# A change to a kernel

A Trainium2 kernel in raw Bass. Each change is traced through the code before it is run; then its result is given, and at the end why.

## The inputs

From the reference program:

~~~python
kernel_name = 'mk_xattn_seq_d2_seqx_r4_999e5a'
~~~

The reference program's inputs, by name, type and shape:

~~~text
x: float32 [1, 2048, 256]
ctx_768: float32 [1, 1601, 192]
L0_xattn_W_proj: float32 [192, 256]
L0_xattn_b_proj: float32 [256]
L0_xattn_g_state: float32 [256]
L0_xattn_beta_state: float32 [256]
L0_xattn_g_input: float32 [256]
L0_xattn_beta_input: float32 [256]
L0_xattn_g_out: float32 [256]
L0_xattn_beta_out: float32 [256]
L0_xattn_W_u: float32 [512, 256]
L0_xattn_b_u: float32 [256]
L0_xattn_W_r: float32 [512, 256]
L0_xattn_b_r: float32 [256]
L0_xattn_W_n: float32 [512, 256]
L0_xattn_b_n: float32 [256]
L1_xattn_ln1_g: float32 [256]
L1_xattn_ln1_b: float32 [256]
L1_xattn_ln2_g: float32 [256]
L1_xattn_ln2_b: float32 [256]
L1_xattn_ln3_g: float32 [256]
L1_xattn_ln3_b: float32 [256]
L1_xattn_sa_wq: float32 [256, 256]
L1_xattn_sa_bq: float32 [256]
L1_xattn_sa_wk: float32 [256, 256]
L1_xattn_sa_bk: float32 [256]
L1_xattn_sa_wv: float32 [256, 256]
L1_xattn_sa_bv: float32 [256]
L1_xattn_sa_wo: float32 [256, 256]
L1_xattn_sa_bo: float32 [256]
L1_xattn_ca_wq: float32 [256, 256]
L1_xattn_ca_bq: float32 [256]
L1_xattn_ca_wk: float32 [256, 192]
L1_xattn_ca_bk: float32 [256]
L1_xattn_ca_wv: float32 [256, 192]
L1_xattn_ca_bv: float32 [256]
L1_xattn_ca_wo: float32 [256, 256]
L1_xattn_ca_bo: float32 [256]
L1_xattn_mlp_w1: float32 [1024, 256]
L1_xattn_mlp_b1: float32 [1024]
L1_xattn_mlp_w2: float32 [256, 1024]
L1_xattn_mlp_b2: float32 [256]
~~~

## The kernel

This version passes the check below. Parts that the changes do not touch are left out, as marked.

~~~python
from contextlib import ExitStack
import numpy as np
import concourse.bass as bass
from concourse import mybir
F32 = mybir.dt.float32
F32R = mybir.dt.float32r
I32 = mybir.dt.int32
ALU = mybir.AluOpType
ACT = mybir.ActivationFunctionType
AX = mybir.AxisListType.X
P = 128
T = 2048
# ... lines 13 to 15 left out
TILES = T // P
CHUNK = 512
CHUNKS = T // CHUNK
TPC = CHUNK // P
LT = -(-L // P)
LLAST = L - (LT - 1) * P
HEADS, HD = 16, 16
GROUPS = 4
GH = HEADS // GROUPS
GP = GROUPS // 2
HID = 4 * D
SCALE = HD ** -0.5
SCALE0 = D ** -0.5
EPS = 1e-5
NPART = 2
ROWS = 3 * HD
SROW = ROWS
NROW = ROWS + NPART
HALF = 64
LPAD = L + 3
CW = CTX + 1
SUM = CTX - P
LAG = 2
RING = 4
QBLOCK = (0, 0, 1)
KBLOCK = (0, 1, 0)
HP = HEADS // 2
QLOADS = 2 * len(QBLOCK)
QSLOADS = QLOADS + 2
KLOADS = 2 * len(KBLOCK)
BOUND = 32.0 / SCALE
AMGM = 64.0
COLS = ["L0_xattn_g_state", "L0_xattn_beta_state", "L0_xattn_g_input",
        "L0_xattn_beta_input", "L0_xattn_b_r", "L1_xattn_ln1_g", "L1_xattn_ln1_b",
        "L1_xattn_ln2_g", "L1_xattn_ln2_b", "L1_xattn_ln3_g", "L1_xattn_ln3_b",
        "L1_xattn_sa_bq", "L1_xattn_sa_bk", "L1_xattn_ca_bq", "L1_xattn_ca_bk",
        "L1_xattn_mlp_b1"]
ROWS0 = ["L0_xattn_b_u", "L0_xattn_b_n", "L0_xattn_g_out", "L0_xattn_beta_out"]
ROWS1 = ["L1_xattn_sa_bv", "L1_xattn_sa_bo", "L1_xattn_ca_bo", "L1_xattn_mlp_b2"]
NCOL = 2 * (len(COLS) - 1) + HID // P
# ... lines 56 to 67 stand in the diff
END_TILES = TPC // 2
END_HIDDEN = (0, 1, 6, 7)
END_TURN = 4
END_OUT = (2, 3, 4, 5)
END_EARLY = 6
class Map:
    def __init__(self, nc, start, end):
        self.nc, self.at, self.end = nc, start, end
    def region(self, nbytes):
        off = self.at
        self.at += -(-nbytes // 32) * 32
        assert self.at <= self.end, (self.at, self.end)
        return off
    def put(self, name, shape, dt, off):
        return self.nc.alloc_sbuf_tensor_at(name, shape, dt, offset=off)
    def new(self, name, shape, dt):
        return self.put(name, shape, dt, self.region(int(np.prod(shape[1:])) * 4))
class Chain:
    def __init__(self, eng, sem):
        self.eng, self.sem, self.base, self.n = eng, sem, 0, 0
    def __call__(self, ins):
        self.n += 1
        ins.then_inc(self.sem, 1)
        self.eng.wait_ge(self.sem, self.base + self.n)
def wait(eng, s, value):
    if not isinstance(value, int) or value > 0:
        eng.wait_ge(s, value)
def pieces(keys):
    return [(n, min(CHUNK, keys - n)) for n in range(0, keys, CHUNK)]
def program(nc, d, out):
    ctx = ExitStack()
    with ctx:
        build(nc, ctx, d, out)
def build(nc, ctx, d, out):
    def sem(name):
        return ctx.enter_context(nc.semaphore(name))
    m = Map(nc, -(-nc.sbuf_base // 32) * 32, nc.sbuf_usable_end)
    ident = m.new("ident", [P, P], F32)
    spread = m.new("spread", [P, P], F32)
    headsum = m.new("headsum", [P, 2, HEADS], F32)
    headR = m.new("headR", [P, 2, HEADS], F32)
    cols = m.new("cols", [P, NCOL + 2], F32)
    rows1 = m.new("rows1", [P, len(ROWS1), D], F32)
    X = m.new("X", [P, TILES, D], F32)
    small = m.new("small", [P, 288], F32)
    flag = m.new("flag", [1, 3], I32)
    oKST = m.region(HP * T * 4)
    oV = m.region(TILES * HEADS * 32 * 4)
    oQST = m.region(HP * CHUNK * 4)
    oP = m.region(4 * 2 * CHUNK * 4)
    oON = m.region(GROUPS * CHUNK * 4 + 2 * CHUNK * 4)
    oREC = m.region(CHUNK * 4)
    oWOP = m.region(GROUPS * D * 4)
    oXH = m.region(TPC * D * 4 + 2 * CHUNK * 4)
    Rp = m.new("Rp", [HEADS, NPART, CHUNK], F32)
    oW1 = m.region(2 * HID * 4)
    oSCR = m.region(8 * CHUNK * 4)
    stack = m.put("stack", [P, HP * T], F32, oKST)
    KST = [stack[:, 0:HP * n].rearrange("p (h n) -> p h n", h=HP) for n in (T, LPAD)]
    V = m.put("V", [P, TILES, HEADS, 32], F32, oV)
    QST = m.put("QST", [P, HP, CHUNK], F32, oQST)
    PX = m.put("PX", [P, 4, 2, CHUNK], F32, oP)
    ONF = m.put("ONF", [P, GP, CHUNK], F32, oON)
    SUMS = m.put("SUMS", [P, CHUNK], F32, oON + GP * CHUNK * 4)
    OT = m.put("OT", [P, 2, CHUNK], F32, oON + GROUPS * CHUNK * 4)
    REC = m.put("REC", [P, CHUNK], F32, oREC)
    WOP = m.put("WOP", [P, GP, D], F32, oWOP)
    XH = m.put("XH", [P, TPC, D], F32, oXH)
    HC = m.put("HC", [P, 2, CHUNK], F32, oXH + TPC * D * 4)
    W1 = m.put("W1", [P, 2, HID], F32, oW1)
    W2 = m.put("W2", [P, HID // P, D], F32, oKST + -(-HP * LPAD * 4 // 32) * 32)
    HIDT = m.put("HIDT", [P, HID // P, CHUNK], F32, oSCR)
    s = Map(nc, oSCR, m.at)
    SQ = s.new("SQ", [P, 2, CHUNK], F32)
    PARTS = s.new("PARTS", [P, 2, NPART, CHUNK], F32)
    R = s.new("R", [HEADS, CHUNK], F32)
# ... lines 144 to 149 stand in the diff
    SAW = m.put("SAW", [P, 3, 2, D], F32, oXH)
    s = Map(nc, oKST, oV)
    ctxT = s.new("ctxT", [P, 2, LPAD], F32)
    WQ = s.new("WQ", [P, 2, D], F32)
    s = Map(nc, oKST + 2 * T * 4, oV)
    CHI = s.new("CHI", [P, 2, LPAD], F32)
    CLO = s.new("CLO", [P, 2, LPAD], F32)
    CN = s.new("CN", [P, LT, 2 * CW], F32)
    WN = s.new("WN", [P, 2, D + 1], F32)
    QP = [m.put("QP0", [P, 4, CHUNK], F32, oP + 4 * CHUNK * 4), m.put("QP1", [P, 4, CHUNK], F32, oKST)]
    OC = m.put("OC", [P, 2, CHUNK], F32, oKST + 4 * CHUNK * 4)
    assert 6 * CHUNK <= 2 * LPAD
    PH = m.put("PH", [P, RING, CHUNK], F32, oV + T * 8)
    PL = m.put("PL", [P, RING, CHUNK], F32, oV + T * 8 + RING * CHUNK * 4)
    PEXP = m.put("PEXP", [P, RING, CHUNK], F32, oV + T * 8 + RING * CHUNK * 4)
    CAKV = m.put("CAKV", [P, 2, 2, D], F32, oP)
    CABV = m.put("CABV", [P, D], F32, oP + 4 * D * 4)
    s = Map(nc, oQST, oQST + 7 * CHUNK * 4)
    CF = s.new("CF", [P, 2, 4, P], F32)
    XT = s.new("XT", [P, 2, CHUNK], F32)
    RPS = s.new("RPS", [P, 2, P], F32)
    TR = s.new("TR", [P, 2, P], F32)
    rows0 = s.new("rows0", [P, len(ROWS0), D], F32)
    W0 = m.put("W0", [P, 3, 4, D], F32, oON)
    CN32 = m.put("CN32", [P, LT, CW], F32, oON)
    XH1 = m.put("XH1", [P, 2, D], F32, oXH + 6 * D * 4)
    XHS = m.put("XHS", [P, 2, 2, D], F32, oXH + 8 * D * 4)
    UZ = m.put("UZ", [P, D], F32, oREC)
    CZ = m.put("CZ", [P, D], F32, oREC + D * 4)
    CD = m.put("CD", [P, D], F32, oWOP)
    E1 = m.put("E1", [P, D], F32, oWOP + D * 4)
    E2 = m.put("E2", [P, D], F32, oWOP + 2 * D * 4)
    TU = m.put("TU", [P, D], F32, oWOP + 3 * D * 4)
    PS = ctx.enter_context(nc.psum_tensor("PS", [P, 8, CHUNK], F32))
    flat = PS[:, :, :].rearrange("p b n -> p (b n)")
    qd = [nc.dram_tensor(f"q_parts_{a}", [NPART, D, T], F32, kind="Internal").ap() for a in range(2)]
    kd = [nc.dram_tensor(f"k_parts_{a}", [NPART, D, (T, L)[a]], F32, kind="Internal").ap() for a in range(2)]
    sd = [nc.dram_tensor(f"shift_{a}", [NPART, HEADS, T], F32, kind="Internal").ap() for a in range(2)]
    od = nc.dram_tensor("ones_rows", [NPART, HP * T], F32, kind="Internal").ap()
    vd = nc.dram_tensor("v_cross", [P, LT * HEADS * 32], F32, kind="Internal").ap()
    def col(name, c=0):
        i = 2 * COLS.index(name) + c
        return cols[:, i:i + 1]
    def row(name):
        if name in ROWS0:
            return rows0[:, ROWS0.index(name), :]
        return rows1[:, ROWS1.index(name), :]
    BRH, NEGM, RS0, STAT, AG, NVAR, NA, NB, NY, NI = 0, 2, 8, 10, 40, 50, 54, 58, 62, 66
    KM, KMT, NCF, QM, QMT, TB, FM, MX = 70, 80, 82, 84, 92, 94, 97, 128
    AGX, NYX, MXP, NMX = 192, 224, 256, 272
    def sm(o, n=1, p=P):
        return small[0:p, o:o + n]
    names = """const_loaded x_loaded w0_loaded cn_loaded xt_loaded pads_cleared x_normed w0_halved
        cakv_loaded cols_loaded rows1_loaded
        saw_loaded w1_loaded w2_loaded v_cleared half_bias dve_chain dve_stepped
        pool_stepped ctx_unit ctx_taken_dve ctx_hi ctx_lo parts_ready parts_stored0 parts_stored1
        k_parts_stored0 k_parts_stored1 squares norms norms_taken shift_ready shift_stored
        v_cross_stored
        l0_q l0_q_hi l0_q_lo l0_max l0_max_taken l0_negmax l0_rows l0_shift
        l0_scores l0_exp l0_lo l0_pv l0_oc l0_routed l0_hat l0_hatT l0_concat
        l0_gates l0_rtanh l0_ubiased l0_rps l0_candps l0_candz l0_cand l0_x1
        ln1_hat ln1_T ln1_taken qkv_unit v_unit_taken out_stored end_stored""".split()
    S = {n: sem(n) for n in names}
    CTX_PARTS = ((0, 2 * CHUNK), (2 * CHUNK, L - 2 * CHUNK))
    s_ctx = [sem(f"ctx_loaded{i}") for i in range(len(CTX_PARTS))]
    per = """scores exp pv heads paired decided sums sums_taken normed y y_taken hat hT hc unit unit_taken gelu mlp
        mlp_taken out_ready flag_row flag wop""".split()
    A = [{n: sem(f"{('self', 'cross')[a]}_{n}") for n in per} for a in range(2)]
    maxima = "q scores max rows split stored chain".split()
    G = [{n: sem(f"{f}_exact_{n}") for n in maxima} for f in ("self", "cross", "last")]
    DECIDES = ((0, 0, CHUNKS), (1, 0, CHUNKS - 1), (1, CHUNKS - 1, 1))
    s_kst = [[sem(f"k_stack0_0_{n}") for n in range(CHUNKS)] + [sem(f"k_stack0_{g}") for g in range(1, GROUPS)],
             [sem(f"k_stack1_{g}") for g in range(GROUPS)]]
    s_vst = [sem(f"v_cross_loaded{g}") for g in range(GP)]
# ... lines 224 to 229 stand in the diff
    pcs = pieces(L)
    MAXES = TPC * len(pcs)
    FIRST_MAX = [(tt, p) for half in range(2) for tt in range(TPC) for p in (2 * half, 2 * half + 1)]
    START = [("v", n) for n in range(6)]
    for n in range(6, LT):
        START += [("max", 2 * (n - 6)), ("max", 2 * (n - 6) + 1), ("v", n)]
    START += [("max", n) for n in range(2 * (LT - 6), MAXES)]
    CONTEXT_KEYS = {1: [("k", 0)], 2: [("k", 1)], 4: [("norm", 0), ("k", 2)], 5: [("k", 3)],
                    7: [("norm", 1), ("k", 4)], 8: [("k", 5)], 10: [("norm", 2), ("k", 6)], 11: [("k", 7)],
                    12: [("norm", 3)]}
    CONTEXT_ORDER = [e for n in sorted(CONTEXT_KEYS) for e in CONTEXT_KEYS[n]]
    def context_bank(e):
        return 6 + CONTEXT_ORDER.index(e) % 2
    stage3, taken3, done3 = [], [], []
    for n in range(CHUNKS):
        vs = [("v", kt, 0, 0) for kt in range(n * TPC, (n + 1) * TPC)]
        ks, qs = ([(kind, n * CHUNK, CHUNK, mm) for mm in range(2)] for kind in "kq")
        norms = [("norm", CHUNKS + 2 * n + i, CHUNK, 0) for i in range(2)]
        stage3.append([(10 * n + i,) + e for i, e in
                       enumerate(ks + vs[:2] + qs[:1] + norms[:1] + qs[1:] + vs[2:] + norms[1:])])
    counts = {"squares": 6 * CHUNKS - 4 * CHUNKS, "v_unit_taken": 0, "norms_taken": CHUNKS}
    for e in sum(stage3, []):
        name = {"v": "v_unit_taken", "norm": "norms_taken"}.get(e[1], "squares")
        counts[name] += 1
        taken3.append((S[name], counts[name]))
        done3.append((done3[-1] if done3 else 0) + (e[1] != "norm"))
    DENSE = {10: 0, 22: 3}
    FIRST, SECOND = stage3[1], stage3[2]
    EARLY = {16: FIRST[0:4], 17: FIRST[8:10], 21: SECOND[8:10]}
    LATE = {16: FIRST[4:8], 19: SECOND[0:4], 20: SECOND[4:8]}
    SLOTS = TILES + TPC + 3
    STEPS = CHUNKS * LT
    def qkv_bank(u):
        return (0, 1, 2, 3)[u % 4] if u < 10 else (0, 1, 4, 5)[u % 4]
    def tile_at(k, behind):
        return k - behind if 0 <= k - behind < TILES else None
# ... lines 266 to 273 left out
    def max_share(k):
# ... lines 275 to 277 left out
        first = (k // TPC + 1) * TPC * len(pcs)
        return [first + m for m in ((0, 1, 2, 3, 4, 5), (6, 7, 8, 9, 10, 11), (12, 13, 14, 15))[j - 1]]
# ... lines 280 to 285 left out
    def wait_parts_stored(eng, n, kind=""):
        for mm in range(2):
            eng.wait_ge(S[f"{kind}parts_stored{mm}"], 16 * n)
    def events(a, first):
        NK = NKS[a]
        ev = {t: [] for t in range(GROUPS * NK)}
# ... lines 292 to 297 left out
        o, rest = (a, REST[a]) if not first else (0, LAST_REST)
        for g in range(GROUPS):
            if g or not first:
# ... lines 301 to 303 left out
        if a == 1 or not first:
# ... lines 305 to 308 left out
            ev[HAT_STEP[a]].append((o, "hat", 0, 0, True))
# ... lines 310 to 314 left out
    def _(sp):
# ... lines 316 to 332 left out
        for half in range(2):
# ... lines 334 to 368 left out
        def load_key_quarter(n):
            wait_parts_stored(sp, n + 1, "k_")
# ... lines 371 to 374 left out
        sp.wait_ge(S["l0_routed"], TILES)
# ... lines 376 to 379 left out
        for a in range(2):
            steps = GROUPS * NKS[a]
# ... lines 382 to 394 left out
            if a == 0:
                sp.wait_ge(S["l0_x1"], TILES)
# ... lines 397 to 403 left out
                for g in range(1, GROUPS):
# ... lines 405 to 407 left out
                for g in range(2, GROUPS):
                    load_q(0, g, s_qst[0][g])
                    load_shift(0, g, s_qst[0][g])
            else:
# ... lines 412 to 414 left out
                for g in range(GROUPS):
                    last = (CHUNKS - 1) * GROUPS * NKS[0] + (g + 1) * NKS[0]
                    sp.wait_ge(A[0]["scores"], 2 * last)
                    if g == GROUPS - 1:
                        sp.wait_ge(A[1]["decided"], 1)
# ... lines 420 to 424 left out
                            sp.dma_start(KST[1][at_:at_ + HD, 2 * g:2 * g + 2, 0:L], rows[odd]) \
                                .then_inc(s_kst[1][g], 16)
                    load_q(0, g, s_qst[1][g])
                    load_shift(0, g, s_qst[1][g])
                    if g % 2:
                        sp.wait_ge(A[0]["pv"], last)
                        sp.dma_start(V[:, 0:LT, (g - 1) * GH:(g + 1) * GH, :],
                                     vd.rearrange("p (k h e) -> p k h e", k=LT, h=HEADS)
                                     [:, :, (g - 1) * GH:(g + 1) * GH, :]).then_inc(s_vst[g // 2], 16)
            def general(f):
                _, c0, n = DECIDES[f]
                sp.wait_ge(A[a]["flag"], decision(f)[2])
                bounded = sp.value_load(flag[0:1, f:f + 1], min_val=0, max_val=1)
                def one(c):
                    for g in range(GROUPS):
                        if g:
                            sp.wait_ge(G[f]["max"], (c * GROUPS + g) * GH * TPC)
                        load_q(c0 + c, g, G[f]["q"])
                    sp.wait_ge(G[f]["split"], c + 1)
                    sp.dma_start(sd[a][:, :, bass.ds((c0 + c) * CHUNK, CHUNK)].rearrange("r h n -> h r n"), Rp[:]) \
                        .then_inc(G[f]["stored"], 16)
                with sp.If(bounded < 1):
                    wait_parts_stored(sp, (1 + a) * CHUNKS + c0 + n)
                    sp.wait_ge(S["shift_stored"], 16 * (a * CHUNKS + c0 + n))
                    if f == 2:
                        sp.wait_ge(A[a]["scores"], 2 * steps)
                        one(0)
                    else:
                        for g in range(GROUPS):
                            sp.wait_ge(s_qst[a][g], 16 * QSLOADS)
                        with sp.Fori(0, n) as c:
                            one(c)
                    sp.wait_ge(G[f]["stored"], 16 * n)
                    if f < 2:
                        for g in range(GROUPS):
                            load_q(0, g, G[f]["q"])
                            load_shift(0, g, G[f]["q"])
# ... lines 462 to 470 stand in the diff
                general(2)
            wait_parts_stored(sp, (2 + a) * CHUNKS)
            sp.wait_ge(S["shift_stored"], 16 * CHUNKS * (a + 1))
            for c in range(1, CHUNKS):
                for g in range(GROUPS):
                    sp.wait_ge(A[a]["scores"], ((c - 1) * steps + (g + 1) * NKS[a]) * 2)
                    load_q(c, g, s_qst[a][g])
                    load_shift(c, g, s_qst[a][g])
        for i in range(TILES - TPC, TILES):
            sp.wait_ge(A[1]["out_ready"], i + 1)
            sp.dma_start(out[i * P:(i + 1) * P, :], XH[:, i % TPC, :]).then_inc(S["end_stored"], 16)
        sp.wait_ge(S["end_stored"], 16 * TPC)
    @block.gpsimd
    def _(gp):
        gp.memset(ctxT[:, :, L:LPAD], 0.0).then_inc(S["pads_cleared"], 1)
        gp.wait_ge(S["pads_cleared"], 1)
        gp.memset(ONES[SUM:SUM + 1, :], 1.0).then_inc(S["pads_cleared"], 1)
        gp.wait_ge(S["pads_cleared"], 2)
        gp.memset(CAKV[HALF:P, 1, 1, :], 0.0).then_inc(S["pads_cleared"], 1)
        gp.wait_ge(S["pads_cleared"], 3)
        gp.memset(V[:], 1.0).then_inc(S["v_cleared"], 1)
        def store_parts(u, dst, n, w, mm, place=None):
            buffer, stored, _ = part_buffer(u if place is None else place)
            gp.wait_ge(S["parts_ready"], u + 1)
            gp.sem_inc(S["pool_stepped"], 1)
            gp.dma_start(dst[:, mm * P:(mm + 1) * P, bass.ds(n, w)].rearrange("r p n -> p r n"),
                         buffer[:, :, 0:w]).then_inc(stored, 16)
        def store_shift(i, a, n):
            gp.wait_ge(S["shift_ready"], i + 1)
            gp.sem_inc(S["pool_stepped"], 1)
            gp.dma_start(sd[a][:, :, bass.ds(n, CHUNK)].rearrange("r h n -> h r n"), Rp[:]) \
                .then_inc(S["shift_stored"], 16)
        gp.wait_ge(S["ctx_taken_dve"], LT)
        gp.dma_start(vd, V[:, 0:LT].rearrange("p k h e -> p (k h e)")).then_inc(S["v_cross_stored"], 16)
        for i, (n, w) in enumerate(pieces(L)):
            for mm in range(2):
                store_parts(CK + 2 * i + mm, kd[1], n, w, mm)
        gp.wait_ge(S["w0_loaded"], 80)
        gp.tensor_scalar(W0[:, 2, 0:2, :], W0[:, 2, 0:2, :], 0.5, None, ALU.mult).then_inc(S["w0_halved"], 1)
        for i in range(CHUNKS):
            if i == 1:
                gp.wait_ge(S["l0_pv"], STEPS)
                gp.memset(V[:, TILES // 2:TILES], 1.0).then_inc(S["v_cleared"], 1)
# ... lines 514 to 522 left out
        with gp.Fori(0, CHUNKS - 1) as c:
            for tt in range(TPC):
                gp.wait_ge(A[1]["out_ready"], c * TPC + tt + 1)
# ... lines 526 to 528 left out
        gp.wait_ge(S["out_stored"], 16 * (TILES - TPC))
    @block.scalar
    def _(act):
        def split(u, bank, w, mm, bias):
            wait(act, S["parts_ready"], u - 1)
            buffer, stored, before = part_buffer(u)
            wait(act, stored, 16 * before)
            wait(act, S["norms"], u // 2)
# ... lines 537 to 583 left out
        def h_taken(i):
            if i >= 2 * TPC:
                act.wait_ge(S["qkv_unit"], done3[10 * (i // TPC - 2) + 9])
            act.wait_ge(S["ln1_T"], i + 1)
# ... lines 588 to 597 left out
        def exps(n):
            kr = key_rows(1, n % LT)
# ... lines 600 to 602 left out
            wait(act, S["l0_pv"], n + 1 - RING)
            act.activation(PH[0:kr, n % RING, :].bitcast(F32R), PS[0:kr, n % 2, :], ACT.Exp, scale=SCALE0)
            act.activation(PEXP[0:kr, n % RING, :], PS[0:kr, n % 2, :], ACT.Exp, scale=SCALE0) \
                .then_inc(S["l0_exp"], 1)
        def routed_out(b):
            act.wait_ge(S["l0_pv"], LT * (b + 1))
            wait(act, S["l0_routed"], TPC * b)
            act.copy(OC[:, 0, :], PS[:, 4, :])
            act.copy(OC[0:SUM + 1, 1, :], PS[0:SUM + 1, 5, :]).then_inc(S["l0_oc"], 1)
        def reset(i):
            act.wait_ge(S["l0_gates"], i + 1)
            wait(act, S["l0_rps"], i)
# ... lines 615 to 636 left out
        def slot(k):
# ... lines 638 to 640 left out
            if b >= CHUNKS:
                if k == TILES:
# ... lines 643 to 668 left out
            if j == 0 and b + 1 < CHUNKS:
                q_hi(b + 1, 1)
            piece(n + 2)
            if g is not None:
                update(g)
            if j == 0:
                piece(n + 3)
                if g is not None:
                    candidate(g)
                if k >= TPC - 1:
                    state_hat(tile_at(k, 3))
                if r is not None:
                    concat(r)
            else:
                if j == TPC - 1 and b + 1 < CHUNKS:
                    shift_row(b + 1)
                state_hat(tile_at(k, 3))
                if r is not None:
                    concat(r)
                if g is not None:
                    candidate(g)
            if h is not None:
                h_taken(h)
        for k in range(SLOTS):
            slot(k)
            if k in DENSE:
                qkv(stage3[DENSE[k]])
        for a in range(2):
            NK, at = NKS[a], A[a]
            steps = GROUPS * NK
            def gelu(q):
                act.wait_ge(at["unit_taken"], HID // P * (q + 1))
                act.activation(HIDT[:], HIDT[:], ACT.Gelu).then_inc(at["gelu"], 1)
            def chunk(c, first):
                for t in range(steps):
                    kr = key_rows(a, t % NK)
                    for half in range(2):
# ... lines 706 to 716 stand in the diff
            chunk(0, True)
            for c in range(1, CHUNKS):
                chunk(c, False)
            if a == 1:
                q = CHUNKS - 1
                units = HID // P
                def end_scaled(half):
                    for i in range(2):
                        act.wait_ge(at["hT"], 2 * (q + half) + i + 1)
                        act.activation(HC[:, i, half * END:(half + 1) * END],
                                       PS[:, END_TURN + i, half * END:(half + 1) * END], ACT.Identity,
                                       scale=col("L1_xattn_ln3_g", i), bias=col("L1_xattn_ln3_b", i)) \
                            .then_inc(at["hc"], 1)
                end_scaled(0)
                act.wait_ge(at["mlp"], q * TPC)
                for n in range(2 * units):
                    half, i = n // units, n % units
                    if n == END_EARLY:
                        end_scaled(1)
                    act.wait_ge(at["unit"], units * q + n + 1)
                    act.activation(HIDT[:, i, half * END:(half + 1) * END],
                                   PS[:, END_HIDDEN[n % len(END_HIDDEN)], 0:END], ACT.Gelu,
                                   bias=col("L1_xattn_mlp_b1", i)).then_inc(at["unit_taken"], 1)
    @block.tensor
    def _(pe):
        def norm(i, w, bank, halves=range(2)):
            pe.wait_ge(S["squares"], 2 * (i + 1))
            for mm in halves:
                ins = pe.matmul(PS[0:HEADS, bank, 0:w + w % 2], headR[:, mm, :].bitcast(F32R),
                                SQ[:, mm, 0:w + w % 2].bitcast(F32R), start=(mm == 0), stop=(mm == 1))
            if 1 in halves:
                ins.then_inc(S["norms"], 1)
        held = {}
        def take(bank, *released):
            if bank in held:
                pe.wait_ge(*held[bank])
            held[bank] = released
# ... lines 754 to 782 left out
        def context_value(kt):
# ... lines 784 to 789 left out
            kr = key_rows(1, kt)
            for c in range(2):
                ins = pe.matmul(PS[0:kr, kt % 4, 0:D], ctxT[:, c, kt * P:kt * P + kr], CAKV[:, 1, c, :],
# ... lines 793 to 821 left out
        def h_transposed(i):
# ... lines 823 to 826 left out
            ins.then_inc(S["ln1_T"], 1)
# ... lines 828 to 844 left out
        def l0_scores(n):
            b, kt = divmod(n, LT)
            kr, q = key_rows(1, kt), QP[b % 2]
            keys = slice(kt * P, kt * P + kr)
# ... lines 849 to 854 left out
            out_ = PS[0:kr, n % 2, :]
# ... lines 856 to 862 left out
        def l0_pv(n):
# ... lines 864 to 868 left out
            kr, first, last = key_rows(1, kt), kt == 0, kt == LT - 1
            pe.wait_ge(S["l0_lo"], n + 1)
            if first:
                for bank in (4, 5):
                    take(bank, S["l0_oc"], b + 1)
            hi, lo = PH[0:kr, n % RING, :].bitcast(F32R), PL[0:kr, n % RING, :].bitcast(F32R)
            for bank, f, w in ((4, 0, P), (5, P, SUM + 1)):
                c_hi, c_lo = (CN[0:kr, kt, o + f:o + f + w].bitcast(F32R) for o in (0, CW))
                pe.matmul(PS[0:w, bank, :], c_hi, hi, start=first, stop=False)
# ... lines 878 to 880 left out
        def route(i):
# ... lines 882 to 886 left out
            wait(pe, S["l0_hat"], i)
# ... lines 888 to 897 left out
        def gates(i):
            pe.wait_ge(S["l0_concat"], i + 1)
            wait(pe, S["l0_candz"], i)
# ... lines 901 to 915 left out
        def slot(k):
# ... lines 917 to 919 left out
            if b >= CHUNKS:
                if k == TILES:
# ... lines 922 to 990 left out
        for k in range(SLOTS):
            slot(k)
# ... lines 993 to 996 left out
        pe.wait_ge(S["squares"], CQ)
        pe.wait_ge(S["v_unit_taken"], TILES)
        pe.wait_ge(S["norms_taken"], 3 * CHUNKS)
        for a in range(2):
            NK, at = NKS[a], A[a]
            steps = GROUPS * NK
            def decide(f):
                row_ready = decision(f)[0]
                pe.wait_ge(A[DECIDES[f][0]]["flag_row"], row_ready)
                pe.matmul(PS[0:1, 7, 0:HEADS], sm(TB + f, 1, HEADS), ident[0:HEADS, 0:HEADS], start=True,
                          stop=True).then_inc(A[DECIDES[f][0]]["flag_row"], 1)
            def wait_k_stack(i):
                ones = 2 if a == 0 and i in (0, CHUNKS, CHUNKS + 1, CHUNKS + 2) else 0
                pe.wait_ge(s_kst[a][i], 16 * (KLOADS + ones))
            def general(f):
                n_chunks = DECIDES[f][2]
                pe.wait_ge(at["flag"], decision(f)[2])
                bounded = pe.value_load(flag[0:1, f:f + 1], min_val=0, max_val=1)
                def one(c):
                    for g in range(GROUPS):
                        pe.wait_ge(G[f]["q"], 16 * QLOADS * (c * GROUPS + g + 1))
                        for j in range(GH):
                            for tt in range(TPC):
                                if g or j or tt:
                                    pe.wait_ge(G[f]["max"], (c * GROUPS + g) * GH * TPC + j * TPC + tt)
                                lo, pair = (j % 2) * HALF, 2 * g + j // 2
                                for b, (n, w) in enumerate(pieces(KEYS[a])):
                                    w += w % 2
                                    ins = pe.matmul(PS[:, b, 0:w],
                                                    QST[lo:lo + ROWS, pair, tt * P:(tt + 1) * P].bitcast(F32R),
                                                    KST[a][lo:lo + ROWS, pair, n:n + w].bitcast(F32R),
                                                    start=True, stop=True)
                                ins.then_inc(G[f]["scores"], 1)
                    pe.wait_ge(G[f]["max"], (c + 1) * GROUPS * GH * TPC)
                    for tt in range(TPC):
                        ins = pe.matmul(PS[0:HEADS, 4, tt * P:(tt + 1) * P], sm(MX + tt * HEADS, HEADS),
                                        ident[:], start=True, stop=True)
# ... lines 1034 to 1039 stand in the diff
                    if f == 2:
                        pe.wait_ge(at["exp"], 2 * steps)
                        one(0)
                    else:
                        with pe.Fori(0, n_chunks) as c:
                            one(c)
                    pe.wait_ge(G[f]["split"], n_chunks)
                    if f < 2:
                        pe.wait_ge(G[f]["q"], 16 * GROUPS * (QLOADS * n_chunks + QSLOADS))
                if f == 1:
                    pe.sem_inc(at["decided"], 1)
            decide(a)
            general(a)
            def scores(c, n, first):
                h = c * steps * 2 + n
                t, half = n // 2, n % 2
                g, kt = t // NK, t % NK
                kr = key_rows(a, kt)
                if first and half == 0:
                    if a == 0 and g == 0 and kt % TPC == 0:
                        wait_k_stack(kt // TPC)
                    if a == 0 and g > 0 and kt == 0:
                        wait_k_stack(CHUNKS + g - 1)
                    if a == 1 and kt == 0:
# ... lines 1064 to 1076 stand in the diff
            def pv(c, t):
                g, kt = t // NK, t % NK
                kr = key_rows(a, kt)
                pe.wait_ge(at["exp"], (c * steps + t) * 2 + 2)
                if a == 1 and kt == 0 and c == 0:
                    pe.wait_ge(s_vst[g // 2], 16)
                if kt == 0:
                    wait(pe, at["heads"], c * GROUPS + g)
                    if a == 1 and c == 0 and g == 0:
# ... lines 1086 to 1092 stand in the diff
                q = c - 1
                s_, value = {"sums": (at["sums_taken"], c * GP + i // 2), "y": (at["y_taken"], q * TPC + i + 1),
                             "h": (at["hc"], 2 * q + i + 1), "u": (at["unit_taken"], 2 * q + i + 1),
                             "n": (S["norms_taken"], 3 * CHUNKS + q + 1),
                             "m": (at["unit_taken"], HID // P * q + i + 1),
                             "o": (at["mlp_taken"], q * TPC + i + 1),
                             "flag": (A[1]["flag"], decision(2)[2])}[kind]
                pe.wait_ge(s_, value)
            def sums(c, g, at=at):
                pe.wait_ge(at["paired"], c * GP + g // 2)
                pe.matmul(PS[:, 7, :], spread[:], SUMS[:], start=True, stop=True).then_inc(at["sums"], 1)
            def piece(kind, i, q, part, at=at):
                first, last = part == 0, part == PARTS_OF[kind] - 1
                def share(n):
                    w = n // PARTS_OF[kind]
                    return range(part * w, (part + 1) * w)
                if kind == "y":
                    if i == 0 and first:
                        pe.wait_ge(at["normed"], (q + 1) * GP)
                        pe.wait_ge(at["wop"], 16)
                    for g in share(GP):
                        ins = pe.matmul(PS[:, 7, 0:D], ONF[:, g, i * P:(i + 1) * P], WOP[:, g, :],
                                        start=(g == 0), stop=(g == GP - 1))
                    if last:
                        ins.then_inc(at["y"], 1)
                if kind == "h":
                    pe.wait_ge(at["hat"], q + 1)
                    for tt in range(TPC):
                        ins = pe.transpose(PS[:, 7, tt * P:(tt + 1) * P],
                                           XH[:, tt, i * P:(i + 1) * P], ident[:])
                    ins.then_inc(at["hT"], 1)
                if kind in ("u", "m"):
                    if first:
                        pe.wait_ge(at["hc"], 2 * q + 2)
                    for c in share(2):
                        ins = pe.matmul(PS[:, 7, :], (CAWQ if kind == "u" else W1)[:, c, i * P:(i + 1) * P],
                                        HC[:, c, :], start=(c == 0), stop=(c == 1))
                    if last:
                        ins.then_inc(at["unit"], 1)
                if kind == "n":
                    norm(3 * CHUNKS + q, CHUNK, 7, share(2))
                if kind == "o":
                    if first:
                        pe.wait_ge(at["gelu"], q + 1)
                    for k in share(HID // P):
                        ins = pe.matmul(PS[:, 7, 0:D], HIDT[:, k, i * P:(i + 1) * P], W2[:, k, :],
                                        start=(k == 0), stop=(k == HID // P - 1))
                    if last:
                        ins.then_inc(at["mlp"], 1)
            def chunk(c, first):
                ev = events(a, first)
                held = None
                scores(c, 0, first)
                for t in range(steps):
                    if t == 0:
                        if not first:
                            pv(c - 1, steps - 1)
                        scores(c, 1, first)
                        scores(c, 2, first)
                    else:
# ... lines 1153 to 1158 stand in the diff
                        if held is not None and part == 0:
                            bank7_taken(*held)
                        co = c if o == a else CHUNKS
                        held = (co, kind, i, A[o])
                        if kind == "sums":
                            sums(co, i, A[o])
                        elif kind == "flag":
# ... lines 1166 to 1172 stand in the diff
                general(2)
                pe.wait_ge(S["w1_loaded"], 16)
                pe.wait_ge(S["w2_loaded"], 16)
            for c in range(1, CHUNKS):
                chunk(c, False)
            pv(CHUNKS - 1, steps - 1)
            if a == 0:
                continue
            sums(CHUNKS, 0)
            q = CHUNKS - 1
            units = HID // P
            def end_projection(g, i):
                return pe.matmul(PS[:, i, 0:D], ONF[:, g, i * P:(i + 1) * P], WOP[:, g, :],
                                 start=(g == 0), stop=(g == GP - 1))
            def end_turn(half):
                pe.wait_ge(at["hat"], q + 1 + half)
                for i in range(2):
                    for tt in range(half * END_TILES, (half + 1) * END_TILES):
                        ins = pe.transpose(PS[:, END_TURN + i, tt * P:(tt + 1) * P],
                                           XH[:, tt, i * P:(i + 1) * P], ident[:])
                    ins.then_inc(at["hT"], 1)
            def end_hidden(half, i):
                n = half * units + i
                if i == 0:
                    pe.wait_ge(at["hc"], 2 * (q + 1 + half))
                if n >= len(END_HIDDEN):
                    pe.wait_ge(at["unit_taken"], units * q + n - len(END_HIDDEN) + 1)
                for c in range(2):
                    ins = pe.matmul(PS[:, END_HIDDEN[n % len(END_HIDDEN)], 0:END], W1[:, c, i * P:(i + 1) * P],
                                    HC[:, c, half * END:(half + 1) * END], start=(c == 0), stop=(c == 1))
                ins.then_inc(at["unit"], 1)
            pe.wait_ge(at["wop"], 16)
            pe.wait_ge(at["normed"], CHUNKS * GP - 1)
            for i in range(TPC):
                end_projection(0, i)
            for half in range(2):
                pe.wait_ge(at["normed"], CHUNKS * GP + half)
# ... lines 1210 to 1225 left out
    def _(ve):
# ... lines 1227 to 1270 left out
        def shift_rows(j):
            wait(ve, S["shift_stored"], 16 * j)
# ... lines 1273 to 1282 left out
        def v_features(n, kr):
            return V[0:kr, n, :, :].rearrange("p (b r) (q e) -> p b (r q) e", r=2, e=HD)[:, :, 0:4:3, :]
# ... lines 1285 to 1302 left out
        for kind, n in START:
# ... lines 1304 to 1310 left out
            kr = key_rows(1, n)
            if n == 0:
                ve.wait_ge(S["v_cleared"], 1)
            ve.tensor_tensor(v_features(n, kr), PS[0:kr, n % 4, 0:D].rearrange("p (b r e) -> p b r e", r=2, e=HD),
                             CABV[0:kr].rearrange("p (b r e) -> p b r e", r=2, e=HD),
# ... lines 1316 to 1339 left out
        def x_stats(tiles):
# ... lines 1341 to 1345 left out
            if tiles.stop < TILES:
                return
            for i in range(TILES):
                ins = ve.bn_aggr(sm(AGX + 2 * i, 2), sm(96 + 6 * i, 6))
            ch(ins)
            rsqrt(TILES, ch, ag=AGX, y=sm(NYX, TILES), tmp=(128, 144, 160, 176))
            mean = sm(AGX, 2 * TILES).rearrange("p (n two) -> p n two", two=2)[:, :, 0:1].rearrange("p n o -> p (n o)")
            ve.scalar_tensor_tensor(out=sm(NMX, TILES), in0=mean, scalar=-1.0, in1=sm(NYX, TILES),
# ... lines 1354 to 1358 left out
        def qkv(entries):
            for u, kind, n, w, mm in entries:
# ... lines 1361 to 1372 left out
                elif kind == "v":
# ... lines 1374 to 1377 left out
                    if n == TILES // 2:
# ... lines 1379 to 1385 left out
        def lower(n):
            kr = key_rows(1, n % LT)
            ve.wait_ge(S["l0_exp"], n + 1)
            ve.tensor_tensor(PL[0:kr, n % RING, :].bitcast(F32R), PEXP[0:kr, n % RING, :], PH[0:kr, n % RING, :],
                             ALU.subtract).then_inc(S["l0_lo"], 1)
        def norms(r, f, h):
# ... lines 1392 to 1396 left out
            first = 0 if f is not None else 1 if r is not None else 2
            last = 2 if h is not None else 1 if r is not None else 0
            if last >= first:
                rsqrt(last - first + 1, ch, i=first)
# ... lines 1401 to 1404 left out
            if h is not None:
                wait(ve, S["ln1_T"], h - 1)
# ... lines 1407 to 1440 left out
        def slot(k):
# ... lines 1442 to 1500 left out
        for k in range(SLOTS):
            slot(k)
            if k in DENSE:
                qkv(stage3[DENSE[k]])
        for a in range(2):
            NK, at = NKS[a], A[a]
# ... lines 1507 to 1518 left out
            def general(f):
                bounded = ve.value_load(flag[0:1, f:f + 1], min_val=0, max_val=1)
                gch = Chain(ve, G[f]["chain"])
                def one(c):
                    gch.base, gch.n = c, 0
                    for g in range(GROUPS):
                        for j in range(GH):
                            for tt in range(TPC):
                                n = (c * GROUPS + g) * GH * TPC + j * TPC + tt
                                ve.wait_ge(G[f]["scores"], n + 1)
# ... lines 1529 to 1546 left out
            def copy_heads(c, g, at=at, NK=NK):
                u = c * GROUPS + g - 1
                ve.wait_ge(at["pv"], (u + 1) * NK)
                half, pair = OT[:, (g - 1) % 2, :], ONF[:, (g - 1) % GROUPS // 2, :]
                ve.tensor_copy(half, PS[:, 6, :]).then_inc(at["heads"], 1)
                ve.wait_ge(at["heads"], u + 1)
                if g % 2:
                    if g == 1 and 0 < c < CHUNKS:
                        ve.wait_ge(at["y"], c * TPC)
                    elif a == 1 and g == 1 and c == 0:
                        ve.wait_ge(A[0]["y"], CHUNKS * TPC)
# ... lines 1558 to 1569 left out
            def divide(c, g, half, a=a, at=at):
# ... lines 1571 to 1575 left out
                pair = ONF[:, (g - 1) % GROUPS // 2, :]
# ... lines 1577 to 1586 left out
            def piece(kind, i, q, a=a, at=at):
# ... lines 1588 to 1602 left out
                if kind == "u":
                    ve.wait_ge(at["unit"], 2 * q + i + 1)
                    wait(ve, S[f"parts_stored{i}"], 16 * (CQ // 2 + q - CHUNKS))
# ... lines 1606 to 1659 left out
            def chunk(c, first):
                ev = events(a, first)
                for t in range(GROUPS * NK):
                    for o, kind, i, part, last in ev[t]:
                        co = c if o == a else CHUNKS
                        if kind == "copy":
                            copy_heads(co, i, A[o], NKS[o])
                        elif kind == "sums":
                            sums(co, i, A[o])
                        elif kind == "divide":
                            divide(co, i, part, o, A[o])
                        elif kind == "hat":
                            standardise(co - 1, A[o])
                        elif kind == "flag":
                            decide(2)
                        elif last:
                            piece(kind, i, co - 1, a=o, at=A[o])
                if a == 1 and not first:
# ... lines 1678 to 1722 left out
        for half in range(2):
# ... lines 1724 to 1737 left out
~~~

## The check

Each version is built for the chip and then run in the instruction-level simulator with its race detector on. The run must end, and the outputs must be finite and agree with the reference within bounds. A version can fail by a data race, a semaphore race, a deadlock, NaN or inf, wrong values, a read of memory that it has not written, or a refusal by the build. The simulator fills memory that was never written with NaN and refuses most reads of bytes that still belong to an earlier tile.

## Change 1, to the kernel above

~~~diff
--- before.py
+++ after.py
@@ -56,12 +56,12 @@
 LOWER, UPPER = NCOL, NCOL + 1
 PARTS_OF = {"y": 1, "h": 1, "u": 2, "n": 2, "m": 2, "o": 4, "flag": 1}
 REST = [
-    {"y": [5, 8, 11, 14], "h": [21, 23], "u": [26, 28, 30, 32], "n": [38, 40]},
+    {"y": [6, 9, 12, 15], "h": [21, 25], "u": [29, 37, 41, 45], "n": [52, 56]},
     {"y": [5, 7, 9, 11], "h": [17, 18], "m": list(range(19, 27)) + list(range(29, 35)) + [35, 35],
      "o": [37, 37, 39, 39, 42, 42, 43, 43, 45, 45, 46, 46, 48, 48, 49, 49]},
 ]
 LAST_REST = {"y": [5, 7, 9, 11], "h": [18, 19], "u": [22, 23, 24, 25], "n": [30, 31], "flag": [36]}
-HAT_STEP = (16, 13)
+HAT_STEP = (17, 13)
 GELU_STEP = 36
 LOOK = 3
 END = CHUNK // 2
@@ -144,6 +144,7 @@
     CAWQ = s.new("CAWQ", [P, 2, D], F32)
     NQ = m.put("NQ", [P, CHUNK], F32, oQST + 7 * CHUNK * 4)
     KPARTS = m.put("KPARTS", [P, 2, NPART, CHUNK], F32, oW1)
+    PX2 = m.put("PX2", [P, 2, 2, CHUNK], F32, oW1)
     ONES = m.put("ONES", [P, LPAD], F32, oW1)
     KA = m.put("KA", [P, 3, D], F32, oW1)
     hF = m.put("hF", [P, 2, 2 * CHUNK], F32, oP)
@@ -224,6 +225,14 @@
     s_qst = [[sem(f"q_stack{a}_{g}") for g in range(GROUPS)] for a in range(2)]
     NKS = (TILES, LT)
     KEYS = (T, L)
+    HALVES = 2 * CHUNKS * GROUPS * NKS[0]
+    PLACES = (6, 4)
+    def score_slot(a, h):
+        return 2 * ((a * HALVES + h) % LOOK)
+    def exp_place(a, h):
+        if a == 1:
+            return PX[:, (h + 2) % 4]
+        return PX2[:, h % 6 - 4] if h % 6 >= 4 else PX[:, h % 6]
     def key_rows(a, kt):
         return min(P, KEYS[a] - kt * P)
     CK, SQK, CQ = 0, 2 * CHUNKS, 6 * CHUNKS
@@ -462,9 +471,9 @@
             general(a)
             if a == 0:
                 sp.dma_start(WOP[:], d["sawo"].rearrange("(g p) n -> p g n", p=P)).then_inc(A[0]["wop"], 16)
-                sp.wait_ge(S["ln1_T"], TILES)
+            else:
+                sp.wait_ge(A[0]["pv"], HALVES // 2)
                 sp.dma_start(W1[:], d["w1T"].rearrange("(c p) n -> p c n", p=P)).then_inc(S["w1_loaded"], 16)
-            else:
                 sp.dma_start(W2[:], d["w2T"].rearrange("(c p) n -> p c n", p=P)).then_inc(S["w2_loaded"], 16)
                 sp.wait_ge(A[0]["y"], CHUNKS * TPC)
                 sp.dma_start(WOP[:], d["cawo"].rearrange("(g p) n -> p g n", p=P)).then_inc(A[1]["wop"], 16)
@@ -706,11 +715,13 @@
                         h = (c * steps + t) * 2 + half
                         act.wait_ge(at["scores"], h + 1)
                         if half == 0:
-                            wait(act, at["pv"], c * steps + t - 1)
+                            wait(act, at["pv"], c * steps + t + 1 - PLACES[a] // 2)
                             if a == 1 and first and t < 2:
-                                act.wait_ge(A[0]["pv"], CHUNKS * GROUPS * NKS[0] - 1 + t)
-                        slot = 2 * ((2 * t + half) % LOOK)
-                        act.activation(PX[0:kr, (2 * t + half) % 4, :, :], PS[0:kr, slot:slot + 2, :],
+                                act.wait_ge(A[0]["pv"], HALVES // 2 - 2 + 2 * t)
+                            if a == 0 and first and t == 2:
+                                wait_parts_stored(act, CHUNKS, "k_")
+                        slot = score_slot(a, h)
+                        act.activation(exp_place(a, h)[0:kr, :, :], PS[0:kr, slot:slot + 2, :],
                                        ACT.Exp, scale=SCALE).then_inc(at["exp"], 1)
                     if a == 1 and t == GELU_STEP and not first:
                         gelu(c - 1)
@@ -1034,6 +1045,7 @@
                     ins.then_inc(G[f]["rows"], 1)
                 with pe.If(bounded < 1):
                     if f == 1:
+                        pe.wait_ge(A[0]["exp"], HALVES)
                         pe.sem_inc(at["decided"], 1)
                     for i in range(len(s_kst[a])):
                         wait_k_stack(i)
@@ -1064,13 +1076,13 @@
                         wait_k_stack(g)
                 if kt == 0 and half == 0:
                     pe.wait_ge(s_qst[a][g], 16 * QSLOADS * (c + 1))
-                wait(pe, at["exp"], h - 1 if n < 2 else h - 2)
-                if a == 1 and first and n < 2:
-                    pe.wait_ge(A[0]["exp"], 2 * CHUNKS * GROUPS * NKS[0] - 1 + n)
+                wait(pe, at["exp"], h - 2)
+                if a == 1 and first and n < LOOK:
+                    pe.wait_ge(A[0]["exp"], HALVES - 2 + n)
                 pair = 2 * g + half
                 for jj in range(2):
                     lo = jj * HALF
-                    ins = pe.matmul(PS[0:kr, 2 * (n % LOOK) + jj, :],
+                    ins = pe.matmul(PS[0:kr, score_slot(a, h) + jj, :],
                                     KST[a][lo:lo + NROW, pair, kt * P:kt * P + kr].bitcast(F32R),
                                     QST[lo:lo + NROW, pair, :].bitcast(F32R), start=True, stop=True)
                 ins.then_inc(at["scores"], 1)
@@ -1086,7 +1098,7 @@
                         pe.wait_ge(A[0]["heads"], CHUNKS * GROUPS)
                 for j in range(GH):
                     ins = pe.matmul(PS[32 * j:32 * j + 32, 6, :], V[0:kr, kt, 2 * (g // 2 * GH + j) + g % 2, :],
-                                    PX[0:kr, (2 * t + j // 2) % 4, j % 2, :],
+                                    exp_place(a, 2 * (c * steps + t) + j // 2)[0:kr, j % 2, :],
                                     start=(kt == 0), stop=(kt == NK - 1))
                 ins.then_inc(at["pv"], 1)
             def bank7_taken(c, kind, i, at=at):
@@ -1153,6 +1165,8 @@
                         if 2 * t + 2 < 2 * steps:
                             scores(c, 2 * t + 2, first)
                         pv(c, t - 1)
+                    if a == 0 and 2 * t + 3 < 2 * steps:
+                        scores(c, 2 * t + 3, first)
                     for o, kind, i, part, last in ev[t]:
                         if kind in ("copy", "divide", "hat"):
                             continue
@@ -1166,7 +1180,7 @@
                             decide(2)
                         else:
                             piece(kind, i, co - 1, part, at=A[o])
-                    if 2 * t + 3 < 2 * steps:
+                    if a == 1 and 2 * t + 3 < 2 * steps:
                         scores(c, 2 * t + 3, first)
             chunk(0, True)
             if a == 1:
~~~

### Trace

1. The diff, in order.
 - `REST[0]`: new steps for y, h, u, n in self-attention chunks 1 to 3 (bank 7, semaphores `y`, `hT`, `unit`, `norms`). `HAT_STEP[0]` goes from 16 to 17.
 - `PX2`: new name at `oW1`, [P,2,2,CHUNK].
 - `HALVES`, `PLACES`, `score_slot`, `exp_place`: continuous score slots, and six exp places for a=0.
 - SP: the load of `W1` moves to a=1, behind `A[0]["pv"]`.
 - ACT: new `pv` waits, a `k_parts` wait, new places.
 - PE `general(1)`: a wait on `A[0]["exp"]` inside the If.
 - PE `scores`: new waits and slots. PE `pv`: reads `exp_place`.
 - PE `chunk`: for a=0, `scores(2t+3)` moves ahead of the events.

2. Score slots. HALVES = 2·4·4·16 = 512. Score h writes slot h%3, last used by h-3, and `wait(pe, at["exp"], h - 2)` covers exps 0 to h-3. For a=1, h=0 takes slot 512%3 = 2, last used by score 509 of a=0. The wait is exp ≥ 510, which covers 0 to 509. For h=1 and h=2 it is 511 and 512. `n < LOOK` includes all three. Banks reach 5 at most, clear of 6 and 7. This closes.

3. Exp places, a=0. Step T uses places 2T%6 and the next, last read by `pv` of T-3. The wait is pv ≥ T+1-3 = T-2, so pv 0 to T-3 are complete. At chunk 1, t=0, T=64: pv ≥ 62. The reader's index `2 * (c * steps + t) + j // 2` is the same global h. Closed by that line.

4. The change to a=1. Its h=0 takes `PX[:, 2]`. In a=0, h=506 gave 506%6 = 2, which is T=253, needing pv ≥ 254; the wait is 256-2+0 = 254. Its h=2 takes place 0, and 510%6 = 0, T=255, needing 256; the wait is 256. Inside a=1, four places with pv ≥ T-1 free T-2. This closes.

5. Bytes at `oW1`. HID = 4·256 = 1024 with D = 16·16, so the region is 8192 bytes, and `PX2` is 2·2·512·4 = 8192. It ends where the region ends. Its first write is h=4, at t=2, after `wait_parts_stored(act, CHUNKS, "k_")`, which waits for the DMA reads of `KPARTS` by full count (16·4 on each semaphore). The Trainium skill says the full completion count means all data has landed. The last readers of `ONES` and `KA` are in lines left out. Both are early uses of the region that the passing version already overlaid with `KPARTS`.

6. W1's move. `PX2` is last read by pv, and `sp.wait_ge(A[0]["pv"], HALVES // 2)` waits for 256, all of them. SP at g=3 already waits `A[0]["pv"]` ≥ last = 3·64+64 = 256 for `vd`, so no new cycle arises. PE takes `w1_loaded` only after chunk 0 of a=1. This closes.

7. `general(1)`: exp ≥ 512 is already implied by PE's own last `pv`, which waits (255)·2+2 = 512. It adds no cycle.

8. The moved scores. At t, `scores(2t+3)` waits exp ≥ 2t+1, that is, step t's first half. ACT's step t needs pv ≥ t-2, and `pv(c, t-1)` is already issued. `2t+3` is odd, so no q-stack wait is taken there. This closes.

9. Bank 7 and the new REST. `PARTS_OF["u"]` is 2, so [29, 37, 41, 45] gives unit 0 its parts at 29 and 37, and unit 1 its parts at 41 and 45. The old list gave 26, 28 and 30, 32. In `piece`, part 0 runs c=0 with `start=True`; part 1 runs c=1 with `stop=True`, and only `if last: ins.then_inc(at["unit"], 1)`. Bank 7 is therefore held by an unfinished unit from step 29 to step 37. Does another bank 7 user fall between?

10. `sums(c, g)` also writes `PS[:, 7, :]`. Its wait is `at["paired"], c * GP + g // 2`, and the tail call is `sums(CHUNKS, 0)`, so the calls are g=0 (the previous chunk's second pair) and g=2 (groups 0 and 1). For g=2 the copy of group 1 waits `(u + 1) * NK` pvs, u = 4c+1. That is pv of step 31, issued at t=32. So on PE the g=2 sums cannot stand before step 32.

11. How late can it stand? The event lines for copy, sums and divide are left out, so the exact step is not printed. The g=0 sums must precede y, which stood at 5, because y waits `normed`, so that offset is below about 5. All three old lists keep a gap just after 2·NK: u ends at 32 and n starts at 38 for NK=16; m runs to 26 and resumes at 29; LAST_REST has 25, then 30. These gaps fit a small offset, and for NK=16 the g=2 sums stands at about 33 or 34. The new list also skips 33 in its spacing of four, but the skip falls inside a unit.

12. Trip by hand, a=0, c=1, q=0. At t=29, u unit 0 part 0: `held = (1, "u", 0, A[0])`, and `unit` is not incremented. At t≈33 the sums event comes with part 0, so `bank7_taken(*held)` runs: "u" gives `(at["unit_taken"], 2 * q + i + 1)`, a wait for 1. Who raises it for a=0? The taker of unit 0 follows `ve.wait_ge(at["unit"], 2 * q + i + 1)` in `piece`, reached only under `elif last`, at step 37. `unit` rises only from PE's part 1 at step 37, behind the waiting PE.

13. Can another increment of `A[0]["unit_taken"]` come first? ACT's printed increments stand under `if a == 1`, on `A[1]`. For self-attention only the u pieces feed `unit`, and chunk 1 is the first chunk with a rest. VE meanwhile reaches its own sums event and needs `at["sums"]` from the same blocked PE. PE is in program order, so it never reaches step 37. Without the bank wait, the sums matmul with `start=True` would have destroyed the partial unit, but the wait comes first.

14. The other new steps. y at 6 to 15 follows g=0's normalisation. Hat at 17 follows y at 15, and h at 21 and 25 follows hat. Unit 1 at 41 and 45 crosses no even boundary. n at 52 and 56 lies past 48, which is odd g=3 and has no sums. Only unit 0 straddles.

15. Weighing. Slots, exp places, the `W1` load and the moved scores close. The split of unit 0 around the g=2 sums makes PE wait for a release that needs PE's own later matmul, on every schedule, in chunk 1 of self-attention. The remaining doubt is the unprinted step of that sums event, bounded to 32 from below and by the old gaps from above. The forecast is a deadlock.

Verdict before the run: it deadlocks (chance of passing: 10 in 100).

### Result

The version deadlocked.

~~~text
DeadlockException: Deadlock detected!
simulate(): machine quiescent with 9 timeline(s) still parked — deadlock:
  Core 0: PE waits for DVE, DVE waits for PE.
  The program has branches, so an instruction said to be still to come may never run.
  Core 0: PE is stuck at I-7642 (EventSemaphore, just before kernel.py:1115): self_unit_taken (Sem183) is 0 and must be >= 1. DVE I-15434 (TensorScalarPtr, kernel.py:1620) would add 1, but comes 5 instructions after I-15424, where DVE is stuck; 7 more instructions would add to it.
  Core 0: DVE is stuck at I-15424 (TensorCopy, kernel.py:1582): self_sums (Sem174) is 2 and must be >= 3. PE I-7643 (Matmult, kernel.py:1115) would add 1, but comes 1 instruction after I-7642, where PE is stuck; 5 more instructions would add to it.
  Core 0: ACT is stuck at I-2359 (EventSemaphore, just before kernel.py:724): self_scores (Sem168) is 200 and must be >= 201. PE I-7646 (Matmult, kernel.py:1085) would add 1, but comes 3 instructions after I-7642, where PE is stuck; 311 more instructions would add to it.
  Core 0: PL is stuck at I-1074 (EventSemaphore, just before kernel.py:505): parts_ready (Sem123) is 24 and must be >= 25. DVE I-15440 (TensorTensor, kernel.py:1269) would add 1, but comes 8 instructions after I-15424, where DVE is stuck; 7 more instructions would add to it.
  Core 0:
~~~

## Trying a fix

Step 12 found it: PE awaits `self_unit_taken` (0, needs 1) before the sums matmul; DVE awaits `self_sums` 3 before its take. ACT's 200 scores place this at step 34. Both parts of unit 0 must precede it; `[52, 56]` and unit 1 straddle nothing.

~~~diff
--- before.py
+++ after.py
@@ -57,5 +57,5 @@
 PARTS_OF = {"y": 1, "h": 1, "u": 2, "n": 2, "m": 2, "o": 4, "flag": 1}
 REST = [
-    {"y": [6, 9, 12, 15], "h": [21, 25], "u": [29, 37, 41, 45], "n": [52, 56]},
+    {"y": [6, 9, 12, 15], "h": [21, 25], "u": [29, 31, 41, 45], "n": [52, 56]},
     {"y": [5, 7, 9, 11], "h": [17, 18], "m": list(range(19, 27)) + list(range(29, 35)) + [35, 35],
      "o": [37, 37, 39, 39, 42, 42, 43, 43, 45, 45, 46, 46, 48, 48, 49, 49]},
~~~

Unit 0 now finishes at step 31, before group 1's last `pv` is issued at 32, so DVE can take it ahead of its sums event. Unit 1 stays at 41 and 45. No count or space changes. The remaining risk is a fault this early stop hid: the old readers of `oW1` in left-out lines, the crossing into cross-attention, or the later `W1` load. Those closed in the trace, so passing is likely. Chance of passing: 87 in 100.

The patched version passed the check.

The pass confirms that ending unit 0 at step 31 removes the cycle, so the patch cures the fault; it was not run on a chip. It gives up only the eight-step spacing of unit 0's parts. The note before the patch says both parts "must precede it", which is too strict: by the waits, both after the sums of step 34, and before unit 1, would also serve (not run). That note also says the remaining risks "closed in the trace", which is not so for the old readers of `oW1`: step 5 left the last readers of `ONES` and `KA` unseen. That unit 1 and `[52, 56]` straddle nothing rests partly on left-out event lines, and the pass agrees with it.

## Why change 1 failed

The rule, from `bank7_taken(*held)` and `if last: ins.then_inc(at["unit"], 1)`: a bank 7 user must finish its last part before the next user's first part, whether of its own kind or another, because the release waited for there depends on that last part. The old steps 26, 28 and 30, 32 put both units ahead of the `g=2` sums. On a chip the same semaphore waits could not be met, so it would hang (not run).

The trace in hindsight. The forecast of a deadlock was right, and steps 9 to 13 decided it. Step 11 rested on left-out event lines and inferred "about 33 or 34" from the gaps in the old lists; the score count puts the event at step 34. Step 5 left open the last readers of `ONES` and `KA`, whose lines are left out. The patched version differs from the failing one only in `REST[0]`, so it keeps `PX2` there, and the simulator's check raised nothing; that settles nothing about the chip. The score slots, exp places and moved `W1` load of steps 2 to 8 likewise stand in the patched version, which passes.

To carry over. When the steps of multi-part work in a shared PSUM bank are respaced, check that no other user of that bank has an event between the first and last part. The release wait placed before that user may depend on a part issued later on the same engine.
